# Last-pair schedule of the small per-pair steps, spare SBUF for the weighted products, and finer-grained waits before the gram, folded-weight and output matmuls

A Trainium2 kernel in raw Bass, reviewed for correctness before it was run.

## The reference

~~~python
import numpy as np
import jax
import jax.numpy as jnp
def _softmax(x, axis=-1):
    return jax.nn.softmax(x, axis=axis)
def _gelu(x):
    return jax.nn.gelu(x, approximate=True)
def _silu(x):
    return jax.nn.silu(x)
def _sigmoid(x):
    return jax.nn.sigmoid(x)
def _layernorm(x, axis=-1, eps=1e-05):
    m = jnp.mean(x, axis=axis, keepdims=True)
    v = jnp.var(x, axis=axis, keepdims=True)
    return (x - m) / jnp.sqrt(v + eps)
def _scatter_add(tgt, idx, src, axis=0):
    return tgt.at[idx].add(src)
def _segment_sum(src, seg, n):
    return jax.ops.segment_sum(src, seg, n)
kernel_name = 'mk_conv_preact_d1_conv_nchw384_r2_1af4f1'
def setup_inputs(seed: int=0):
    np.random.seed(seed)
    _w = jnp.asarray
    def _rec_inputs():
        import jax
        import jax.numpy as jnp
        _gk = jax.random.key(seed)
        x = -0.0003483 + 1 * jax.random.normal(jax.random.fold_in(_gk, 1), (16, 192, 48, 48), jnp.float32)
        return x
    x = _rec_inputs()
    def _L0_conv_setup():
        import jax, jax.numpy as jnp
        import numpy as np
        EPS = 1e-12
        key = jax.random.key(seed)
        k1, k2, k3 = jax.random.split(key, 3)
        b, c, H, W = (16, 192, 48, 48)
        heads = 8
        x = jax.random.normal(k1, (b, c, H, W), dtype=jnp.float32)
        w_qkv = jax.random.normal(k2, (c, 3 * c), dtype=jnp.float32) / np.sqrt(c)
        temperature = jnp.ones((1, heads, 1, 1), dtype=jnp.float32)
        w_out = jax.random.normal(k3, (c, c), dtype=jnp.float32) / np.sqrt(c)
        b_out = jnp.zeros((c,), dtype=jnp.float32)
        return {'x': x, 'w_qkv': w_qkv, 'temperature': temperature, 'w_out': w_out, 'b_out': b_out}
    _L0_conv_all = _L0_conv_setup()
    _L0_conv_in = {k: v for k, v in _L0_conv_all.items() if k in ('w_qkv', 'temperature', 'w_out', 'b_out')}
    del _L0_conv_all
    return {'x': x, 'L0_conv_w_qkv': _L0_conv_in['w_qkv'], 'L0_conv_temperature': _L0_conv_in['temperature'], 'L0_conv_w_out': _L0_conv_in['w_out'], 'L0_conv_b_out': _L0_conv_in['b_out']}
def reference(x, L0_conv_w_qkv, L0_conv_temperature, L0_conv_w_out, L0_conv_b_out):
    import jax
    import jax.numpy as jnp
    def _L0_conv_ref(x, w_qkv, temperature, w_out, b_out):
        import jax, jax.numpy as jnp
        import numpy as np
        EPS = 1e-12
        b, c, H, W = x.shape
        h = temperature.shape[1]
        d = c // h
        n = H * W
        xt = x.reshape(b, c, n).transpose(0, 2, 1)
        qkv = xt @ w_qkv
        q, k, v = jnp.split(qkv, 3, axis=-1)
        q = q.reshape(b, n, h, d).transpose(0, 2, 1, 3)
        k = k.reshape(b, n, h, d).transpose(0, 2, 3, 1)
        v = v.reshape(b, n, h, d).transpose(0, 2, 1, 3)
        q = q / jnp.maximum(jnp.sqrt(jnp.sum(q * q, axis=-2, keepdims=True)), EPS)
        k = k / jnp.maximum(jnp.sqrt(jnp.sum(k * k, axis=-1, keepdims=True)), EPS)
        k = k * temperature
        attn = jnp.einsum('bhpn,bhnq->bhpq', k, q)
        attn = jax.nn.softmax(attn, axis=-1)
        out = jnp.einsum('bhnp,bhpq->bhnq', v, attn)
        out = out.transpose(0, 2, 1, 3).reshape(b, n, c)
        out = out @ w_out + b_out
        out = out.transpose(0, 2, 1).reshape(b, c, H, W)
        return out
    def _gn(v, G=32, eps=1e-05):
        B_, C_, H_, W_ = v.shape
        g = v.reshape(B_, G, C_ // G, H_, W_)
        m = jnp.mean(g, axis=(2, 3, 4), keepdims=True)
        s = jnp.var(g, axis=(2, 3, 4), keepdims=True)
        return ((g - m) / jnp.sqrt(s + eps)).reshape(v.shape)
    def _ln_c(v, eps=1e-06):
        m = jnp.mean(v, axis=1, keepdims=True)
        s = jnp.var(v, axis=1, keepdims=True)
        return (v - m) / jnp.sqrt(s + eps)
    def _ln_t(v, eps=1e-05):
        m = jnp.mean(v, axis=-1, keepdims=True)
        s = jnp.var(v, axis=-1, keepdims=True)
        return (v - m) / jnp.sqrt(s + eps)
    def _to_tokens(v):
        B_, C_, H_, W_ = v.shape
        return v.reshape(B_, C_, H_ * W_).transpose(0, 2, 1)
    def _from_tokens(t, like):
        B_, C_, H_, W_ = like.shape
        return t.transpose(0, 2, 1).reshape(B_, C_, H_, W_)
    x = x + _L0_conv_ref(_gn(x), L0_conv_w_qkv, L0_conv_temperature, L0_conv_w_out, L0_conv_b_out)
    return x
_drawn_inputs = setup_inputs
def setup_inputs(seed=0):
    import zlib
    import numpy as np
    out = dict(_drawn_inputs(seed))
    spreads = {'L0_conv_temperature': (1.0, 0.2), 'L0_conv_b_out': (0.0, 0.1)}
    factors = {}
    for name, (base, spread) in spreads.items():
        noise = np.random.default_rng([zlib.crc32(name.encode()), seed]).standard_normal(out[name].shape)
        drawn = base * np.exp(spread * noise) if base else spread * noise
        out[name] = jnp.asarray(drawn.astype(out[name].dtype))
    for name, factor in factors.items():
        out[name] = (out[name] * factor).astype(out[name].dtype)
    return out
~~~

## The kernel before

This version passed the check below.

Parts that the change does not touch are left out, as marked.

~~~python
from contextlib import ExitStack
import numpy as np
import concourse.bass as bass
from concourse import mybir
ALU = mybir.AluOpType
ACT = mybir.ActivationFunctionType
F32 = mybir.dt.float32
F16 = mybir.dt.float16
BF16 = mybir.dt.bfloat16
AX_X = mybir.AxisListType.X
P = 128
HEADS = 8
CG = 6
GN_EPS = 1e-5
NORM_EPS = 1e-12
NX = 3
TOK_RING = 4
RING = 4
LOAD_LAG = 2
AHEAD = 3
XN_RING = 3
GN_COL = 400
X_SCALE = 1 / 8
M_SCALE = 8.0
W_SCALE = 16.0
A_SCALE = 16.0
NORM_FACTOR = W_SCALE * X_SCALE ** 2
LOGIT_FACTOR = NORM_FACTOR / (W_SCALE ** 2 * X_SCALE ** 2)
M_EVAC = M_SCALE / (W_SCALE ** 2 * A_SCALE)
G_C, G_HL, G_B = 192, 256, 448
PE_A = {0: ["flip"], 8: ["v"], 11: ["m"]}
PE_B = {0: ["gram"], 1: ["sums"], "in 4": ["w0"], "in 7": ["w1"], 11: ["scores"], 13: ["squares"]}
ACT_A = {0: ["h6"], 1: ["h7"], 3: ["x8"], 4: ["h8"], 6: ["exp"], 11: ["v"], 14: ["m"]}
ACT_B = ["x0", "x1", "x2", "h0", "h1", "t2", "t0", "t1", "h2", "x3", "h3", "p", "x4", "h4", "x5", "h5", "x6", "x7"]
POOL_B = ["power", 0, 1, 2, 3, 4, "norms", 5, 6, 7, 8]
VEC_A = {0: ["soft_in"], 3: ["soft_out"], 7: ["v"], 11: ["m0"], 13: ["m1"], 17: ["stats"]}
VEC_B = {0: ["gram"], 1: ["var"], 3: ["z"], 5: ["t2"], 7: ["t0", "t1"], 10: ["lo"], 13: ["norms"], 17: ["spread", "bn", "bn", "bn", "bn"]}
FIRST_PE_A = {17: ["sums"]}
FIRST_PE_B = {0: ["gram"], 2: ["w0"], 7: ["w1", "scores", "squares"]}
FIRST_ACT_A = {1: [6, 7], 2: [9], 3: [10], 4: [12], 5: [13], 6: [14]}
FIRST_ACT_B = ["h0", "h1", "x2", "h2", "t2", "t0", "t1", "x3", "p", "h3", "x4", "h4", "x5"]
FIRST_POOL_B = ["power", 0, 1, 2, 3, "norms", 4, 5, 6, 7, 8]
FIRST_VEC_A = {17: ["bn"] * 7 + ["stats"]}
FIRST_VEC_B = {0: ["var", "gram", "wm", "v0", "v1", "z", "t2", "t0"],
               1: ["t1", "lo", "bn", "norms", "wo", "spread", "bn", "bn", "bn"]}
FIRST_BN = (0, 2, 2, 2, 1)
BN_A = {1: 2, 5: 4, 9: 6, 11: 2}
BN_EARLY = 4
POOL_SECONDS = (3, 5)
BY_VECTOR_1 = 2
SECOND_PE_A = {3: ["flip"], 10: ["v"], 13: ["m"]}
SECOND_ACT_A = {0: ["h5"], 1: ["x6"], 2: ["h6"], 3: ["x7"], 4: ["h7"], 5: ["x8"], 6: ["exp"], 7: ["h8"], 12: ["v"], 15: ["m"]}
LAST_PE_A = {0: ["m"]}
LAST_PE_B = {0: ["gram"], 2: ["w0"], 3: ["w1"], 6: ["scores"], 7: ["squares"], 11: ["flip"], 16: ["v"]}
LAST_ACT_A = {0: ["m"]}
LAST_ACT_B = ["t2", "t0", "t1", "p", "exp", "v"]
LAST_POOL_B = ["norms"]
LAST_VEC_A = {0: ["m0", "m1"]}
LAST_VEC_B = {0: ["gram"], 2: ["z"], 3: ["t2", "t0", "t1"], 4: ["lo"], 6: ["norms"], 9: ["spread"], 11: ["soft_in"], 13: ["soft_out"], 15: ["v"]}
SUMS_AT = next(n for n, what in PE_B.items() if "sums" in what)
def preact_attention(nc, x, w_qkv, temperature, w_out, b_out, ident, ident16, groups, headmask, out):
    B, C, H, W = x.shape
    N = H * W
    D = C // HEADS
    C1 = C - P
    PAIRS = B // 2
    SLOTS = N // P
    HC = C // 2
    NH = HEADS // 2
    GROUPS = 3
    GW = N // GROUPS
    BW = GW // 2
    TILE = 3 * N
    ROWS = [(t, g) for g in range(GROUPS) for t in ((1, 0, 2) if g == 1 else (0, 2, 1))]
    OUTS = [(t, g * GW + k * BW) for t, g in ROWS for k in (0, 1)]
    NO = len(OUTS)
    CHUNKS = [(t, g) for g in range(GROUPS) for t in (0, 2, 1)]
    NC_ = len(CHUNKS)
    NB = N // BW
    MINIS = [(t, s) for s in range(NB) for t in (0, 2, 1)]
    FIRST = [(t, g) for t in (1, 0, 2) for g in range(GROUPS)]
    WHOLE = 12
    HIGH_BY_VECTOR = (8, 11)
    BY_POOL = [k for k, (t, s) in enumerate(MINIS) if t == 0 or (t == 2 and s in POOL_SECONDS)]
    BY_VECTOR = [k for k in range(len(MINIS)) if k not in BY_POOL]
    assert (SLOTS + NO) % RING == 0 and NO % RING == SLOTS % RING
    assert C == 192 and GW % P == 0 and SLOTS % 6 == 0 and PAIRS % 2 == 0
    x_d = x.rearrange("b c h w -> b c (h w)")
    o_d = out.rearrange("b c h w -> b c (h w)")
    with ExitStack() as ctx:
        def sb(name, shape, dt=F32):
            return ctx.enter_context(nc.sbuf_tensor(name, shape, dt))
        def sem(name):
            return ctx.enter_context(nc.semaphore(name))
# ... lines 95 to 97 left out
        hl = sb("hl", [P, 2, N], F16)
        xn = sb("xn", [P, XN_RING, GW])
        tok = sb("tok", [P, TOK_RING, 2, 384], F16)
        w0 = sb("w0", [P, 3 * C])
# ... lines 102 to 135 left out
        tq = sb("tq", [P, 3, 2, C], F16)
        pw16 = sb("pw16", [P, 3, 2, 2 * C + P - HC], F16)
        side = sb("side", [P, 3, 2], F16)
        n8 = sb("n8", [HC, 8])
# ... lines 140 to 147 left out
        vl = sb("vl", [HC, 2, 2 * C], F16)
        mh0 = sb("mh0", [P, 2, C], F16)
        ml0 = sb("ml0", [P, 2, C], F16)
        mh1 = sb("mh1", [P, 2, C], F16)
        ml1 = sb("ml1", [P, 3, P], F16)
        g_ps = ctx.enter_context(nc.psum_tensor("g_ps", [P, 2, 512], F32))
        s_ps = ctx.enter_context(nc.psum_tensor("s_ps", [P, 2, 512], F32))
        u_ps = ctx.enter_context(nc.psum_tensor("u_ps", [P, RING, 512], F32))
        z_ps = s_ps[:, 1, 0:C].bitcast(F16)
        def slot_ps(j):
            return u_ps[:, j % RING, 0:384].bitcast(F16)
        def slot_words(j):
            return u_ps[:, j % RING, 0:384]
        def block_ps(n):
            return u_ps[:, (SLOTS + n) % RING, 0:BW]
        qk_ps = s_ps[0:HC, 1, 0:2 * C].rearrange("p (b j c) -> p b j c", b=2, j=2)
        def t_ps(k):
            return g_ps[:, k, 0:2 * C] if k < 2 else s_ps[:, 0, 0:2 * C]
        n_ps = s_ps[:, 0, 5 * HC:5 * HC + 8]
        lz = s_ps[0:HC, 0, 4 * HC:5 * HC].rearrange("p (a d) -> p a d", a=4)
        ez = s_ps[0:HC, 1, 4 * HC:5 * HC].rearrange("p (a d) -> p a d", a=4)
        am = s_ps[0:HC, 1, 0:4 * HC].rearrange("p (a g d) -> p a g d", a=4, g=NH)
        def sums_ps(first):
            return s_ps[:, 1, GN_COL:GN_COL + 18] if first else u_ps[:, (SLOTS + SUMS_AT + 3) % RING, GN_COL:GN_COL + 18]
        c_group = sem("c_group")
        c_small = sem("c_small")
        c_in = sem("c_in")
        fills = sem("fills")
        wv_tr = sem("wv_tr")
        x_in = [[[sem(f"x_in{t}_{g}_{m}") for m in (0, 1)] for g in range(GROUPS)] for t in range(3)]
        stored = [[sem(f"stored{t}_{g}") for g in range(GROUPS)] for t in range(3)]
        hl_in = [sem(f"hl_in{g}") for g in range(GROUPS)]
        bn_done = sem("bn_done")
        aggr = sem("aggr")
# ... lines 182 to 205 left out
        gfull = sem("gfull")
        gh_ok = sem("gh_ok")
        gl_ok = sem("gl_ok")
        z_mm = sem("z_mm")
# ... lines 210 to 236 left out
        STAT, GVAR, NORM, SOFT, ATTN = 6, 4, 2, 5, 6
# ... lines 238 to 241 left out
        T_AT = (2, 3, 1)
# ... lines 243 to 265 left out
        def _(sp):
# ... lines 267 to 308 left out
            for q in range(NX):
# ... lines 310 to 313 left out
                if q == 1:
                    sp.dma_start(w0[:, :], w_qkv[0:P, :]).then_inc(c_in, 16)
                    sp.dma_start(w1[0:C1, :], w_qkv[P:C, :]).then_inc(c_in, 16)
                    sp.dma_start(w1[C1:P, :], w_qkv[P:C, :]).then_inc(c_in, 16)
                    sp.dma_start(wo[:, :, :], w_out.rearrange("(j p) c -> p j c", j=2)).then_inc(c_in, 16)
                if q == 2:
# ... lines 320 to 338 left out
            for t, g in ROWS:
                sp.wait_ge(stored[t][g], PAIRS * (32 if t == 1 else 16))
        @block.gpsimd
        def _(pool):
            def first_split():
                pool.wait_ge(norm, NORM)
                for n, k in enumerate(BY_POOL):
# ... lines 346 to 350 left out
                    pool.wait_ge(h0_ok, high_count(k))
                    nc.gpsimd.tensor_tensor(l_sb[:, 0, t, cols], at, h_sb[:, 0, t, cols], ALU.subtract).then_inc(l0_pool, 1)
            def lows(terms, base, length):
                ch = Chain(pool, low_ok, base, length)
# ... lines 355 to 368 left out
            def split(q, par, cs):
                for c in cs:
# ... lines 371 to 377 left out
                    nc.gpsimd.tensor_tensor(l_sb[:, par, t, cols], xn[:, c % XN_RING, :], h_sb[:, par, t, cols],
                                            ALU.subtract).then_inc(l_ok, 1)
            def group_power(q, par):
                pool.wait_ge(var_ok, q + 1)
# ... lines 382 to 415 left out
        def _(act):
# ... lines 417 to 439 left out
            def high_constants():
# ... lines 441 to 448 left out
                nc.scalar.mul(woh[:, :, 0:C], wo[:, :, :], W_SCALE)
                nc.scalar.mul(woh[:, :, C:C + P], wo[:, :, 0:P], W_SCALE).then_inc(high_ok, 1)
            def split(q, par, what):
                t, g = CHUNKS[int(str(what)[-1])]
# ... lines 453 to 458 left out
            def to_tok(q, j):
                act.wait_ge(tr_mm, q * SLOTS + j + 1)
                need(act, gram_mm, q * SLOTS + j + 1 - TOK_RING)
                nc.scalar.copy(tok[:, j % TOK_RING, :, :].rearrange("p b n -> p (b n)").bitcast(F32), slot_words(j)
                               ).then_inc(tok_a, 1)
            def exp(q):
                act.wait_ge(soft, (q + 1) * SOFT)
                nc.scalar.activation(ez[:, :, :], lz[:, :, :], ACT.Exp).then_inc(exp_ok, 1)
            def high_v(q):
                for b in (0, 1):
                    act.wait_ge(v_mm, 2 * q + b + 1)
                    nc.scalar.copy(vh[:, b, :], s_ps[0:HC, b, 0:2 * C]).then_inc(vh_ok, 1)
            def high_m(q):
                act.wait_ge(m_mm, 2 * q + 1)
                nc.scalar.mul(mh0[:, :, :].rearrange("p b c -> p (b c)"), s_ps[:, 0, 0:2 * C], M_EVAC).then_inc(mh_ok, 1)
                act.wait_ge(m_mm, 2 * q + 2)
                for b in (0, 1):
                    r = slice(C1 * b, C1 * b + C1)
                    ins = nc.scalar.mul(mh1[r, b, :], s_ps[r, 1, 0:C], M_EVAC)
                ins.then_inc(mh_ok, 1)
                act.wait_ge(mh_ok, 3 * q + 2)
                for b in (0, 1):
                    ins = nc.scalar.copy(mh1[C1 * (1 - b):C1 * (1 - b) + C1, b, :], mh1[C1 * b:C1 * b + C1, b, :])
                ins.then_inc(mh_ok, 1)
            def small_gram(q):
                act.wait_ge(gram_mm, (q + 1) * SLOTS)
                for b in (0, 1):
                    nc.scalar.copy(e16[:, b, :], g_ps[:, b, G_C:512]).then_inc(e_ok, 1)
            def high_gram(q):
                for b in (0, 1):
                    act.wait_ge(gfull, 2 * q + b + 1)
                    nc.scalar.copy(q16[:, b, 0, :], g_ps[:, b, 0:256]).then_inc(gh_ok, 1)
            def high_t(q, k):
                src = g_ps[:, k, :] if k < 2 else s_ps[:, 0, :]
                act.wait_ge(t_mm, 3 * q + T_AT[k])
                nc.scalar.copy(tq[:, k, 0, :], src[:, 0:C]).then_inc(th_ok, 1)
            def high_products(q):
                need(act, n_mm, q)
                for k in (2, 0, 1):
                    act.wait_ge(pw_ok, 3 * q + T_AT[k])
                    nc.scalar.copy(pw16[:, k, 0, 0:2 * C], t_ps(k)).then_inc(ph_ok, 1)
            small_steps = {"p": high_products, "t0": lambda q: high_t(q, 0), "t1": lambda q: high_t(q, 1), "t2": lambda q: high_t(q, 2),
                           "exp": exp, "v": high_v, "m": high_m}
            def of_chunk(what):
                return isinstance(what, int) or what[0] in "xh"
            def step(p, par=None, half=None):
                first = isinstance(p, int) and p < 0
                loop = not isinstance(p, int)
                par = p % 2 if not loop else par
                gram, small, norm_next = loop or p + 1 < PAIRS, not first, loop or p + 2 < PAIRS
                if first:
                    high_constants()
                    act.wait_ge(norm, NORM)
                    for k in range(6):
                        first_high(k)
                for j in range(SLOTS):
                    if gram:
                        to_tok(p + 1, j)
                    for what in hooks(p, FIRST_ACT_A, ACT_A, LAST_ACT_A, PAIRS - 1, SECOND_ACT_A).get(j, ()):
                        if first:
                            first_high(what)
                        elif of_chunk(what):
                            if gram:
                                split(p + 1, 1 - par, what)
                        elif small:
                            small_steps[what](p)
                if gram:
                    small_gram(p + 1)
                    high_gram(p + 1)
                for what in hooks(p, FIRST_ACT_B, ACT_B, LAST_ACT_B, PAIRS - 2):
                    if of_chunk(what):
                        if norm_next:
                            split(p + 2, par, what)
                    elif gram:
                        small_steps[what](p + 1)
            for_pairs(act, step)
        @block.vector
        def _(dve):
            V = nc.vector
            V.memset(minus_half[:, :], -0.5).then_inc(out_ok, NO)
            V.memset(wl1[C1:P, :], 0.0)
            V.memset(pw16[:, :, :, 2 * C:], 0.0)
            ones = ((0, slice(0, P), 0), (1, slice(0, P), 1), (2, slice(0, C1), 0), (2, slice(C1, P), 1))
            for k, rows, b in ones:
# ... lines 543 to 552 left out
            def out_weights():
                dve.wait_ge(high_ok, 1)
                for cols, n in ((slice(0, C), C), (slice(C, C + P), P)):
                    V.scalar_tensor_tensor(out=wol[:, :, cols], in0=wo[:, :, 0:n], scalar=W_SCALE, in1=woh[:, :, cols],
                                           op0=ALU.mult, op1=ALU.subtract).then_inc(wo_ok, 1)
            def mixed_weights():
                dve.wait_ge(high_ok, 1)
                for b in (0, 1):
                    r = slice(C1 * b, C1 * b + C1)
                    V.scalar_tensor_tensor(out=wml[r, b, :], in0=w1[r, qk], scalar=W_SCALE, in1=wmh[r, b, :],
                                           op0=ALU.mult, op1=ALU.subtract).then_inc(wm_ok, 1)
            def value_weights():
                dve.wait_ge(wv_tr, 1)
                wv_ps = u_ps[0:HC, RING - 1, 0:2 * C].rearrange("p (j c) -> p j c", j=2)
                V.tensor_scalar(wvh[:, :, :], wv_ps, W_SCALE, None, ALU.mult).then_inc(wv_ok, 1)
                dve.wait_ge(wv_ok, 1)
                V.scalar_tensor_tensor(out=wvl[:, :, :], in0=wv_ps, scalar=W_SCALE, in1=wvh[:, :, :],
                                       op0=ALU.mult, op1=ALU.subtract).then_inc(wv_ok, 1)
            def first_value(i):
                t, part = MINIS[BY_VECTOR[i]]
# ... lines 573 to 614 left out
            def group_variance(q, first):
# ... lines 616 to 625 left out
                V.tensor_scalar(gvar[:, :], gvar[:, :], GN_EPS, GN_EPS, ALU.add, ALU.max).then_inc(var_ok, 1)
            def norms(q):
                dve.wait_ge(n_mm, q + 1)
                V.tensor_scalar(n8[:, :], n_ps[0:HC, :], NORM_EPS ** 2 * NORM_FACTOR, None, ALU.max).then_inc(diag, 1)
            def spread(q):
                dve.wait_ge(r8_ok, q + 1)
                dve.wait_ge(s_mm, q + 1)
                V.tensor_tensor(qk_s[:, :, :].rearrange("p (b j) c -> p b j c", b=2), qk_ps,
                                r8[:, 4:8].rearrange("p (b j) -> p b j", b=2).unsqueeze(3).to_broadcast([HC, 2, 2, HC]),
                                ALU.mult).then_inc(qk_ok, 1)
            def softmax_in(q):
                dve.wait_ge(flip_mm, q + 1)
                dve.wait_ge(rk_ok, q + 1)
# ... lines 639 to 646 left out
            def softmax_out(q):
# ... lines 648 to 657 left out
                ch.then(V.tensor_copy(ax[:, 0, :, :, :], am))
                ch.then(V.tensor_tensor(ax[:, 1, :, :, :], am, ax[:, 0, :, :, :], ALU.subtract))
            def low_v(q):
                for b in (0, 1):
                    dve.wait_ge(vh_ok, 2 * q + b + 1)
                    V.tensor_tensor(vl[:, b, :], s_ps[0:HC, b, 0:2 * C], vh[:, b, :], ALU.subtract).then_inc(vl_ok, 1)
            def lowm(dst, src, hi):
                return V.scalar_tensor_tensor(out=dst, in0=src, scalar=M_EVAC, in1=hi, op0=ALU.mult, op1=ALU.subtract)
            def low_m0(q):
                dve.wait_ge(mh_ok, 3 * q + 1)
                lowm(ml0[:, :, :].rearrange("p b c -> p (b c)"), s_ps[:, 0, 0:2 * C],
                     mh0[:, :, :].rearrange("p b c -> p (b c)")).then_inc(ml_ok, 1)
            def low_m1(q):
                dve.wait_ge(mh_ok, 3 * q + 2)
                l1 = ml1[:, :, :].rearrange("p t c -> p (t c)")
                lowm(l1[0:C1, 0:C], s_ps[0:C1, 1, 0:C], mh1[0:C1, 0, :])
                lowm(l1[C1:P, C:2 * C], s_ps[C1:P, 1, 0:C], mh1[C1:P, 1, :]).then_inc(ml_ok, 1)
            def low_gram(q):
                for b in (0, 1):
                    dve.wait_ge(gh_ok, 2 * q + b + 1)
                    V.tensor_tensor(q16[:, b, 1, :], g_ps[:, b, 0:256], q16[:, b, 0, :], ALU.subtract
                                    ).then_inc(gl_ok, 1)
            def z_copy(q):
                dve.wait_ge(z_mm, q + 1)
                V.tensor_copy(z16[:, :, :].rearrange("p b c -> p (b c)"), z_ps).then_inc(z_ok, 1)
            def low_t(q, k):
                src = g_ps[:, k, :] if k < 2 else s_ps[:, 0, :]
                dve.wait_ge(th_ok, 3 * q + T_AT[k])
                V.tensor_tensor(tq[:, k, 1, :], src[:, 0:C], tq[:, k, 0, :], ALU.subtract).then_inc(tl_ok, 1)
                dve.wait_ge(tl_ok, 3 * q + T_AT[k])
                V.scalar_tensor_tensor(out=src[:, 0:2 * C], in0=src[:, 0:2 * C], scalar=W_SCALE, in1=(w1 if k == 2 else w0)[:, 0:2 * C],
                                       op0=ALU.mult, op1=ALU.mult).then_inc(pw_ok, 1)
            def low_products(q):
                for k in (2, 0, 1):
                    dve.wait_ge(ph_ok, 3 * q + T_AT[k])
                    V.tensor_tensor(pw16[:, k, 1, 0:2 * C], t_ps(k), pw16[:, k, 0, 0:2 * C], ALU.subtract).then_inc(pl_ok, 1)
            def result(q, n):
                (t, c), w = OUTS[n], BW
                dve.wait_ge(out_mm, q * NO + n + 1)
                xs = xcol(q, t, c, w)
                V.scalar_tensor_tensor(out=xs, in0=block_ps(n), scalar=bias[:, t:t + 1], in1=xs,
                                       op0=ALU.add, op1=ALU.add).then_inc(out_ok, 1)
            small_steps = {"gram": low_gram, "z": z_copy, "t0": lambda q: low_t(q, 0), "t1": lambda q: low_t(q, 1),
                           "t2": lambda q: low_t(q, 2), "lo": low_products, "norms": norms, "spread": spread, "soft_in": softmax_in,
                           "soft_out": softmax_out, "v": low_v, "m0": low_m0, "m1": low_m1}
            def step(p):
                first, gram, small, norm_next = p < 0, p + 1 < PAIRS, p >= 0, p + 2 < PAIRS
                now = [(p + 2, k) for k in range(0 if first else BN_EARLY, 3 * NB)] if norm_next else []
                later = [(p + 3, k) for k in range(BN_EARLY)] if p + 3 < PAIRS else []
                def pieces(todo, count):
                    for _ in range(count if todo else 0):
                        piece(*todo.pop(0))
                def norm_step(what):
                    if what == "var":
                        group_variance(p + 2, first)
                    else:
                        channel_stats(p + 2)
                if first:
                    order = [CHUNKS.index(chunk) * 2 + i for chunk in FIRST for i in (0, 1)]
                    for n, k in enumerate(order):
                        piece(0, k, n % NB == NB - 1)
                    channel_stats(0)
                    group_variance(0, True)
                    value_weights()
                    pieces(now, 4)
# ... lines 723 to 730 left out
                for j in range(SLOTS):
                    for what in hooks(p, FIRST_VEC_A, VEC_A, LAST_VEC_A, PAIRS - 1).get(j, ()):
                        if what == "stats":
                            if norm_next:
# ... lines 735 to 761 left out
        def _(pe):
            def mm(dst, lhs, rhs, start, stop=False):
                return nc.tensor.matmul(dst, lhs, rhs, start=start, stop=stop, skip_group_check=True)
            def transpose_wv():
# ... lines 766 to 783 left out
            def transposes(q, par, j):
# ... lines 785 to 798 left out
                bank = slot_ps(j).rearrange("p (b n) -> p b n", b=2)
                px = slice(P * j, P * j + P)
                for b in (0, 1):
                    nc.tensor.transpose(bank[:, b, 0:P], h_sb[:, par, 2 * b, px], id16[:, :])
                    nc.tensor.transpose(bank[:, b, 256:384], l_sb[:, par, 2 * b, px], id16[:, :])
                nc.tensor.transpose(bank[:, :, P:P + C1], h_sb[:, par, 1, px], id16[:, :])
                nc.tensor.transpose(bank[:, :, P + C1:P + 2 * C1], l_sb[:, par, 1, px], id16[:, :]).then_inc(tr_mm, 1)
            def gram(q, j):
                in_tok(q, j)
                if j == 0:
                    need(pe, tl_ok, 3 * q)
                    need(pe, pl_ok, 3 * q)
                first, end = j == 0, j == SLOTS - 1
                for b in (0, 1):
                    s = tok[:, j % TOK_RING, b, :]
                    bank = g_ps[:, b, :]
                    mm(bank.rearrange("p (r c) -> p r c", r=2)[:, :, 0:C], s[:, 0:P], s[:, 0:384], first)
                    mm(bank[:, G_C:G_C + C1], s[:, P:256], s[:, P:C], False)
                    last = mm(bank[:, G_B:G_B + C1], s[:, 256:384], s[:, P:C], False)
                last.then_inc(gram_mm, 1)
            def finish_gram(q):
                def wide(bank, e, end):
                    mm(bank[:, 0:P], e[:, 128:256], id16[:, :], False)
                    mm(bank[:, 0:P], id16[:, :], e[:, 128:256], False)
                    mm(bank[:, P:C], id16[:, :], e[:, 64:128], False)
                    return mm(bank[:, P:C], id16[:, :], e[:, 256:320], False, end)
                def corner(bank, e, end):
                    mm(bank[0:C1, G_C:G_C + C1], e[C1:P, 0:C1], id16[C1:P, C1:P], False)
                    return mm(bank[0:C1, G_C:G_C + C1], id16[C1:P, C1:P], e[C1:P, 0:C1], False, end)
                for b, parts_ in ((0, (wide, corner)), (1, (corner, wide))):
                    pe.wait_ge(e_ok, 2 * q + b + 1)
                    parts_[0](g_ps[:, b, :], e16[:, b, :], False)
                    parts_[1](g_ps[:, b, :], e16[:, b, :], True).then_inc(gfull, 1)
            def gram_weights(q, ready):
                z = z16
                if q == 0:
                    if not ready:
                        pe.wait_ge(high_ok, 1)
                    pe.wait_ge(low_ok, 4 if ready else 2)
                if not ready:
                    pe.wait_ge(gl_ok, 2 * q + 2)
                else:
                    pe.wait_ge(z_ok, q + 1)
                def whole_rows():
                    for b in (0, 1):
                        dst = g_ps[:, b, 0:2 * C]
                        hi, lo = (q16[:, b, i, 0:P] for i in (0, 1))
                        if not ready:
                            mm(dst, hi, wh0[:, :], True)
                            mm(dst, hi, wl0[:, :], False)
                            mm(dst, lo, wh0[:, :], False)
                        else:
                            mm(dst, z[:, b, 0:P], wh1[:, :], False)
                            mm(dst, z[:, b, 0:P], wl1[:, :], False, True).then_inc(t_mm, 1)
                def shared_rows():
                    if not ready:
                        need(pe, ml_ok, 2 * q)
                    for k in (range(3, 5) if ready else range(3)):
                        for b in (0, 1):
                            dst = s_ps[C1 * b:C1 * b + C1, 0, 0:2 * C]
                            hi, lo = (q16[:, b, i, P:C] for i in (0, 1))
                            lhs, rhs = ((hi, wh0), (hi, wl0), (lo, wh0), (z[:, b, P:C], wh1), (z[:, b, P:C], wl1))[k]
                            last = mm(dst, lhs, rhs[:, :], k == 0, k == 4)
                    if ready:
                        last.then_inc(t_mm, 1)
                if ready:
                    shared_rows()
                    whole_rows()
                    return
                whole_rows()
                shared_rows()
                if q == 0:
                    pe.wait_ge(gstep, GVAR + 1)
                corners = [(b, i, slice(C1 * i, C1 * i + C1)) for b in (0, 1) for i in (0, 1)]
                for b, i, rows in corners:
                    nc.tensor.transpose(z_ps[rows, C * b:C * b + P], q16[:, b, i, P:C], id16[:, :])
                for b, i, rows in corners:
                    last = nc.tensor.transpose(z_ps[rows, C * b + P:C * b + C], q16[0:C1, b, i, C:256], id16[0:C1, 0:C1])
                last.then_inc(z_mm, 1)
            def scores(q):
                pe.wait_ge(tl_ok, 3 * q + 3)
                if q == 0:
                    pe.wait_ge(wm_ok, 2)
                for b in (0, 1):
                    for j in (0, 1):
                        qc = slice(HC * j, HC * j + HC)
                        kc = slice(C + HC * j, C + HC * j + HC)
                        terms = [(tq[:, b, 0, qc], wh0[:, kc]), (tq[:, b, 1, qc], wh0[:, kc]), (tq[:, b, 0, qc], wl0[:, kc]),
                                 (tq[:, 2, 0, qc], wmh[:, b, kc]), (tq[:, 2, 1, qc], wmh[:, b, kc]),
# ... lines 888 to 890 left out
                last.then_inc(s_mm, 1)
            def squares(q):
                pe.wait_ge(pl_ok, 3 * q + 3)
                for a in range(4):
                    c = C - C * (a // 2) + HC * (a % 2)
                    terms = [(pw16[:, k, i, c:c + P], side[:, k, :]) for k in range(3) for i in (0, 1)]
                    dst = n_ps.rearrange("p (s b j) -> p s j b", s=2, b=2)[:, a // 2, a % 2, :]
                    for k, (lhs, one) in enumerate(terms):
                        last = mm(dst, lhs, one, k == 0, k == len(terms) - 1)
                last.then_inc(n_mm, 1)
            def flip(q):
                pe.wait_ge(qk_ok, q + 1)
                for a in range(4):
                    last = nc.tensor.transpose(s_ps[0:HC, 0, HC * a:HC * a + HC], qk_s[:, a, :], id32[0:HC, 0:HC])
                last.then_inc(flip_mm, 1)
            def attn_values(q):
                pe.wait_ge(attn, (q + 1) * ATTN)
                for b in (0, 1):
                    for j in (0, 1):
                        a_hi, a_lo = (ax[:, i, 2 * b + j, :, :].rearrange("p g d -> p (g d)") for i in (0, 1))
                        dst = s_ps[0:HC, b, C * j:C * j + C]
                        mm(dst, a_hi, wvh[:, j, :], True)
                        mm(dst, a_hi, wvl[:, j, :], False)
                        last = mm(dst, a_lo, wvh[:, j, :], False, True)
                    last.then_inc(v_mm, 1)
            def folded_weights(q):
                pe.wait_ge(vl_ok, 2 * q + 2)
                if q == 0:
                    pe.wait_ge(wo_ok, 2)
                for b in (0, 1):
                    for j in (0, 1):
                        c0 = C * j
                        dst = s_ps[:, 0, C * b:C * b + C]
                        mm(dst, vh[:, b, c0:c0 + P], woh[:, j, 0:C], j == 0)
                        mm(dst, vh[:, b, c0:c0 + P], wol[:, j, 0:C], False)
                        last = mm(dst, vl[:, b, c0:c0 + P], woh[:, j, 0:C], False, j == 1)
                last.then_inc(m_mm, 1)
                for j in (0, 1):
                    for k in range(3):
                        for b in (0, 1):
                            v, wo = ((vh, woh), (vh, wol), (vl, woh))[k]
                            last = mm(s_ps[C1 * b:C1 * b + C1, 1, 0:C], v[:, b, C * j + P:C * j + C],
                                      wo[:, j, P * b:P * b + C], j == 0 and k == 0, j == 1 and k == 2)
                last.then_inc(m_mm, 1)
            def result(q, par, n, sums, between):
                (t, c), w = OUTS[n], BW
                h, l = (a[:, par, :, :] for a in (h_sb, l_sb))
                def bank_free(n):
                    if n >= RING:
                        pe.wait_ge(out_ok, (q + 1) * NO + n - RING + 1)
                    elif isinstance(q, int) and q == PAIRS - 1:
                        pe.wait_ge(out_ok, q * NO + NO - RING + (n + SLOTS) % RING + 1)
                def lower_weights(n, start):
                    at = OUTS[n][1]
                    return mm(block_ps(n), ml1[:, 1, :], h[:, 1, at:at + w], start, not start)
                def two_halves(start):
                    dst = block_ps(n)
                    for b in (0, 1):
                        mm(dst[C1 * b:C1 * b + C1, :], mh1[:, b, P - P * b:C - P * b], hl[:, b, c:c + w], start)
                    for k, (m, a) in enumerate(((mh0, h), (mh0, l), (ml0, h))):
                        for b in (0, 1):
                            last = mm(dst[C1 * b:C1 * b + C1, :], m[:, b, P:C], a[:, 2 * b, c:c + w], False,
                                      k == 2 and not start)
                    return last
                if n == 0:
                    pe.wait_ge(ml_ok, 2 * q + 2)
                    pe.wait_ge(mh_ok, 3 * q + 3)
                if n != 5:
                    bank_free(n)
                if n % (NO // GROUPS) == 0:
                    pe.wait_ge(hl_in[n // (NO // GROUPS)], (q + 1) * 64)
                if t != 1:
                    b, dst, x = t // 2, block_ps(n), slice(c, c + w)
                    mm(dst, mh0[:, b, 0:P], h[:, t, x], True)
                    mm(dst, mh0[:, b, 0:P], l[:, t, x], False)
                    mm(dst, mh1[:, b, C1 * b:C1 * b + P], hl[:, b, x], False)
                    mm(dst, ml0[:, b, 0:P], h[:, t, x], False)
                    mm(dst, ml1[:, t, :], h[:, 1, x], False, True).then_inc(out_mm, 1)
                elif n in (4, 16):
                    if sums:
                        pe.wait_ge(gstep, (q + 2) * GVAR + 1)
                    lower_weights(n, True)
                    if n == 4:
                        bank_free(n + 1)
                        lower_weights(n + 1, True)
                    between()
                    two_halves(False).then_inc(out_mm, 1)
                elif n == 5:
                    two_halves(False).then_inc(out_mm, 1)
                elif n == 17:
                    two_halves(True)
                    lower_weights(n, False).then_inc(out_mm, 1)
                else:
                    two_halves(True)
                    if n == 7:
                        between()
                        for k in (6, 7):
                            lower_weights(k, False).then_inc(out_mm, 1)
            small_steps = {"gram": finish_gram, "w0": lambda q: gram_weights(q, False),
                           "w1": lambda q: gram_weights(q, True), "scores": scores, "squares": squares, "flip": flip,
                           "v": attn_values, "m": folded_weights}
            def step(p, par=None, half=None):
                first = isinstance(p, int) and p < 0
                loop = not isinstance(p, int)
                par = p % 2 if not loop else par
                if first:
                    pe.wait_ge(c_group, 48)
                    group_sums(0, True)
                    transpose_wv()
                more, small, norm_next = loop or p + 1 < PAIRS, not first, loop or p + 2 < PAIRS
                if more:
                    for j in range(AHEAD):
# ... lines 1003 to 1041 left out
_INS = ['x', 'L0_conv_w_qkv', 'L0_conv_temperature', 'L0_conv_w_out', 'L0_conv_b_out']
_OUTS = [((16, 192, 48, 48), 'float32')]
def kernel(**inputs):
# ... lines 1045 to 1052 left out
    for name, a in given.items():
        arrays[f"in_{name}_dram"] = a
        args.append(nc.dram_tensor(f"in_{name}_dram", a.shape, _mybir.dt.from_np(a.dtype), kind="ExternalInput").ap())
    for i, (shape, dtype) in enumerate(_OUTS):
        dt = _mybir.dt.from_np(_np.dtype(dtype))
        args.append(nc.dram_tensor(f"out_{i}_dram", shape, dt, kind="ExternalOutput").ap())
# ... lines 1059 to 1063 left out
~~~

## The change

The change shortens the critical chain at the end of the run, where no later pair hides the small steps. For the last pair the weighted products go to the idle `xn` buffer instead of overwriting PSUM, so `weighted_t` no longer waits for `low_t`, and squares and norms start earlier. The tensor engine also starts sooner. `gram_weights` begins on the high half of the gram, `folded_weights` waits batch half by batch half, and the last pair's first four output blocks issue their `mh0` matmuls before `mh1` and the low parts are ready.

~~~diff
--- before.py
+++ after.py
@@ -50,14 +50,14 @@
 BY_VECTOR_1 = 2
 SECOND_PE_A = {3: ["flip"], 10: ["v"], 13: ["m"]}
 SECOND_ACT_A = {0: ["h5"], 1: ["x6"], 2: ["h6"], 3: ["x7"], 4: ["h7"], 5: ["x8"], 6: ["exp"], 7: ["h8"], 12: ["v"], 15: ["m"]}
 LAST_PE_A = {0: ["m"]}
-LAST_PE_B = {0: ["gram"], 2: ["w0"], 3: ["w1"], 6: ["scores"], 7: ["squares"], 11: ["flip"], 16: ["v"]}
+LAST_PE_B = {0: ["gram"], 1: ["w0"], 2: ["w1"], 6: ["squares"], 7: ["scores"], 9: ["flip"], 15: ["v"]}
 LAST_ACT_A = {0: ["m"]}
-LAST_ACT_B = ["t2", "t0", "t1", "p", "exp", "v"]
+LAST_ACT_B = ["t2", "p", "t0", "t1", "exp", "v"]
 LAST_POOL_B = ["norms"]
 LAST_VEC_A = {0: ["m0", "m1"]}
-LAST_VEC_B = {0: ["gram"], 2: ["z"], 3: ["t2", "t0", "t1"], 4: ["lo"], 6: ["norms"], 9: ["spread"], 11: ["soft_in"], 13: ["soft_out"], 15: ["v"]}
+LAST_VEC_B = {0: ["gram"], 1: ["z"], 2: ["y2", "y0", "y1", "lo"], 3: ["l2", "l0", "l1", "norms"], 6: ["spread"], 9: ["soft_in"], 11: ["soft_out"], 14: ["v"]}
 SUMS_AT = next(n for n, what in PE_B.items() if "sums" in what)
 def preact_attention(nc, x, w_qkv, temperature, w_out, b_out, ident, ident16, groups, headmask, out):
     B, C, H, W = x.shape
     N = H * W
@@ -162,8 +162,10 @@
             return u_ps[:, (SLOTS + n) % RING, 0:BW]
         qk_ps = s_ps[0:HC, 1, 0:2 * C].rearrange("p (b j c) -> p b j c", b=2, j=2)
         def t_ps(k):
             return g_ps[:, k, 0:2 * C] if k < 2 else s_ps[:, 0, 0:2 * C]
+        def products(q, k):
+            return xn[:, k, 0:2 * C] if q == PAIRS - 1 else t_ps(k)
         n_ps = s_ps[:, 0, 5 * HC:5 * HC + 8]
         lz = s_ps[0:HC, 0, 4 * HC:5 * HC].rearrange("p (a d) -> p a d", a=4)
         ez = s_ps[0:HC, 1, 4 * HC:5 * HC].rearrange("p (a d) -> p a d", a=4)
         am = s_ps[0:HC, 1, 0:4 * HC].rearrange("p (a g d) -> p a g d", a=4, g=NH)
@@ -495,9 +497,9 @@
             def high_products(q):
                 need(act, n_mm, q)
                 for k in (2, 0, 1):
                     act.wait_ge(pw_ok, 3 * q + T_AT[k])
-                    nc.scalar.copy(pw16[:, k, 0, 0:2 * C], t_ps(k)).then_inc(ph_ok, 1)
+                    nc.scalar.copy(pw16[:, k, 0, 0:2 * C], products(q, k)).then_inc(ph_ok, 1)
             small_steps = {"p": high_products, "t0": lambda q: high_t(q, 0), "t1": lambda q: high_t(q, 1), "t2": lambda q: high_t(q, 2),
                            "exp": exp, "v": high_v, "m": high_m}
             def of_chunk(what):
                 return isinstance(what, int) or what[0] in "xh"
@@ -683,23 +685,29 @@
             def low_t(q, k):
                 src = g_ps[:, k, :] if k < 2 else s_ps[:, 0, :]
                 dve.wait_ge(th_ok, 3 * q + T_AT[k])
                 V.tensor_tensor(tq[:, k, 1, :], src[:, 0:C], tq[:, k, 0, :], ALU.subtract).then_inc(tl_ok, 1)
-                dve.wait_ge(tl_ok, 3 * q + T_AT[k])
-                V.scalar_tensor_tensor(out=src[:, 0:2 * C], in0=src[:, 0:2 * C], scalar=W_SCALE, in1=(w1 if k == 2 else w0)[:, 0:2 * C],
+                if q < PAIRS - 1:
+                    dve.wait_ge(tl_ok, 3 * q + T_AT[k])
+                    weighted_t(q, k)
+            def weighted_t(q, k):
+                dve.wait_ge(t_mm, 3 * q + T_AT[k])
+                V.scalar_tensor_tensor(out=products(q, k), in0=t_ps(k), scalar=W_SCALE, in1=(w1 if k == 2 else w0)[:, 0:2 * C],
                                        op0=ALU.mult, op1=ALU.mult).then_inc(pw_ok, 1)
             def low_products(q):
                 for k in (2, 0, 1):
                     dve.wait_ge(ph_ok, 3 * q + T_AT[k])
-                    V.tensor_tensor(pw16[:, k, 1, 0:2 * C], t_ps(k), pw16[:, k, 0, 0:2 * C], ALU.subtract).then_inc(pl_ok, 1)
+                    V.tensor_tensor(pw16[:, k, 1, 0:2 * C], products(q, k), pw16[:, k, 0, 0:2 * C], ALU.subtract).then_inc(pl_ok, 1)
             def result(q, n):
                 (t, c), w = OUTS[n], BW
                 dve.wait_ge(out_mm, q * NO + n + 1)
                 xs = xcol(q, t, c, w)
                 V.scalar_tensor_tensor(out=xs, in0=block_ps(n), scalar=bias[:, t:t + 1], in1=xs,
                                        op0=ALU.add, op1=ALU.add).then_inc(out_ok, 1)
             small_steps = {"gram": low_gram, "z": z_copy, "t0": lambda q: low_t(q, 0), "t1": lambda q: low_t(q, 1),
-                           "t2": lambda q: low_t(q, 2), "lo": low_products, "norms": norms, "spread": spread, "soft_in": softmax_in,
+                           "t2": lambda q: low_t(q, 2), "l0": lambda q: low_t(q, 0), "l1": lambda q: low_t(q, 1),
+                           "l2": lambda q: low_t(q, 2), "y0": lambda q: weighted_t(q, 0), "y1": lambda q: weighted_t(q, 1),
+                           "y2": lambda q: weighted_t(q, 2), "lo": low_products, "norms": norms, "spread": spread, "soft_in": softmax_in,
                            "soft_out": softmax_out, "v": low_v, "m0": low_m0, "m1": low_m1}
             def step(p):
                 first, gram, small, norm_next = p < 0, p + 1 < PAIRS, p >= 0, p + 2 < PAIRS
                 now = [(p + 2, k) for k in range(0 if first else BN_EARLY, 3 * NB)] if norm_next else []
@@ -835,9 +843,9 @@
                     if not ready:
                         pe.wait_ge(high_ok, 1)
                     pe.wait_ge(low_ok, 4 if ready else 2)
                 if not ready:
-                    pe.wait_ge(gl_ok, 2 * q + 2)
+                    pe.wait_ge(gh_ok, 2 * q + 2)
                 else:
                     pe.wait_ge(z_ok, q + 1)
                 def whole_rows():
                     for b in (0, 1):
@@ -845,8 +853,9 @@
                         hi, lo = (q16[:, b, i, 0:P] for i in (0, 1))
                         if not ready:
                             mm(dst, hi, wh0[:, :], True)
                             mm(dst, hi, wl0[:, :], False)
+                            pe.wait_ge(gl_ok, 2 * q + b + 1)
                             mm(dst, lo, wh0[:, :], False)
                         else:
                             mm(dst, z[:, b, 0:P], wh1[:, :], False)
                             mm(dst, z[:, b, 0:P], wl1[:, :], False, True).then_inc(t_mm, 1)
@@ -913,12 +922,12 @@
                         mm(dst, a_hi, wvl[:, j, :], False)
                         last = mm(dst, a_lo, wvh[:, j, :], False, True)
                     last.then_inc(v_mm, 1)
             def folded_weights(q):
-                pe.wait_ge(vl_ok, 2 * q + 2)
                 if q == 0:
                     pe.wait_ge(wo_ok, 2)
                 for b in (0, 1):
+                    pe.wait_ge(vl_ok, 2 * q + b + 1)
                     for j in (0, 1):
                         c0 = C * j
                         dst = s_ps[:, 0, C * b:C * b + C]
                         mm(dst, vh[:, b, c0:c0 + P], woh[:, j, 0:C], j == 0)
@@ -951,19 +960,30 @@
                         for b in (0, 1):
                             last = mm(dst[C1 * b:C1 * b + C1, :], m[:, b, P:C], a[:, 2 * b, c:c + w], False,
                                       k == 2 and not start)
                     return last
+                def high_rows(n):
+                    t, c = OUTS[n]
+                    x = slice(c, c + w)
+                    mm(block_ps(n), mh0[:, t // 2, 0:P], h[:, t, x], True)
+                    mm(block_ps(n), mh0[:, t // 2, 0:P], l[:, t, x], False)
+                in_front = RING if q == PAIRS - 1 else 0
                 if n == 0:
+                    if in_front:
+                        pe.wait_ge(mh_ok, 3 * q + 1)
+                    for k in range(in_front):
+                        bank_free(k)
+                        high_rows(k)
+                    pe.wait_ge(mh_ok, 3 * q + 3)
                     pe.wait_ge(ml_ok, 2 * q + 2)
-                    pe.wait_ge(mh_ok, 3 * q + 3)
-                if n != 5:
+                if n != 5 and n >= in_front:
                     bank_free(n)
                 if n % (NO // GROUPS) == 0:
                     pe.wait_ge(hl_in[n // (NO // GROUPS)], (q + 1) * 64)
                 if t != 1:
                     b, dst, x = t // 2, block_ps(n), slice(c, c + w)
-                    mm(dst, mh0[:, b, 0:P], h[:, t, x], True)
-                    mm(dst, mh0[:, b, 0:P], l[:, t, x], False)
+                    if n >= in_front:
+                        high_rows(n)
                     mm(dst, mh1[:, b, C1 * b:C1 * b + P], hl[:, b, x], False)
                     mm(dst, ml0[:, b, 0:P], h[:, t, x], False)
                     mm(dst, ml1[:, t, :], h[:, 1, x], False, True).then_inc(out_mm, 1)
                 elif n in (4, 16):
~~~

## The check

The check is the build for the chip, then a run in the instruction-level simulator with its race detector on. The run must end, and the outputs must be finite and agree with the reference within bounds. The ways it can end:

A. it passes
B. a data race: two accesses to the same memory (SBUF, PSUM or DRAM) that nothing orders, a PSUM bank conflict among them
C. a semaphore race: a wait that different increments can meet, or an increment or clear that is not ordered with a wait and can change what the wait sees
D. deadlock or hang: instructions wait on each other for ever, whether the build finds the cycle, the simulator stops, or the run times out
E. NaN or inf turns up in an output or on the way
F. wrong values: finite, but they differ from the reference by more than the check allows
G. a read of memory that was never written or still holds another tile's data, or an access out of bounds
H. the build refuses the kernel: no space, an operand or instruction that the hardware rules do not allow, or a check of the builder such as low-precision accumulation
I. the chip stops the program with an error

## The review, before the run

**`gram_weights` against `low_gram` (highest risk).** The entry wait changes from `pe.wait_ge(gl_ok, 2 * q + 2)` to `pe.wait_ge(gh_ok, 2 * q + 2)`. The `gl_ok` wait now sits after two matmuls.

Those matmuls write `dst = g_ps[:, b, 0:2 * C]`, with `start` on the first. The vector engine computes the low half with `V.tensor_tensor(q16[:, b, 1, :], g_ps[:, b, 0:256], q16[:, b, 0, :], ALU.subtract)`. Columns 0:256 of bank `b` are therefore both its source and part of the destination.

The old wait did two jobs: it said `lo` was ready, and it said the gram in PSUM had been read. The new position keeps only the first. `gh_ok` comes from ScalarE and says nothing about the VectorE read, which itself starts only after `gh_ok`.

Other ordering, trip by trip:
- Middle pairs run `w0` at "in 4". Result 4 has passed `bank_free(4)` and `bank_free(5)`, so VectorE has finished result 1, which follows hook 0 "gram". These look covered by `out_ok`.
- Pair 0 (p = -1) runs no results. PE waits for `high_ok`, `low_ok >= 2` and `gh_ok >= 2`, then writes bank 0. VectorE runs "var" before "gram", so its read may be late. `gstep` is awaited only after `whole_rows`. Nothing visible orders the read.
- For b = 1, PE waits for `gl_ok >= 1`, the b = 0 half, then starts bank 1 at once. The bank 1 read needs `gh_ok >= 2` and may be running.
- The last pair has `w0` at step 1. Results 0 and 1 of pair 6 take no `out_ok` wait, so it is exposed too.

This is a write-after-read race on identical bytes, and it is also a bank conflict. If timing let it through, the low gram would be wrong.

**`squares` against `l2`.** In the last pair VectorE runs `lo` before `l2`. `squares` waits only for `pl_ok`, then writes `n_ps` in bank 0 of `s_ps`. `l2` still reads `s_ps[:, 0, 0:C]`. PE's step 6 is held only by result 2, while `l2` is in hook 3. This is a second unordered pair in one bank. Previously the `low_t` reads preceded `lo`.

**`y2` against ScalarE `t2`.** Both wait only for `t_mm` and read bank 0 of `s_ps`. The Trainium skill's PSUM page counts read against read in one bank and quadrant as a collision.

**`xn` as scratch.** 384 of 768 fp32 columns, three slots: it fits. The last split of pair 7 ends in phase A of p = 6. PE transposes consume all of `h_sb` and `l_sb`, presumably behind `h_ok` and `l_ok` in the hidden lines. VectorE then waits for `t_mm`, so the reuse is ordered.

**Counts.** `T_AT = (2, 3, 1)` matches the 2, 0, 1 order of y, l, t and p. `t_mm`, `th_ok`, `tl_ok`, `pw_ok`, `ph_ok` and `pl_ok` still rise by 3 per pair.

**`q == PAIRS - 1` with a loop value.** ScalarE's and PE's `step` allow for a loop value of `p`, so `q` may not be an int. Unguarded `if q == 0` already built, so it does not raise.

**`folded_weights`.** After `vl_ok` 2q+1, PE writes bank 0 only, already read by both engines; bank 1 is written after 2q+2. Safe.

**`in_front`.** Blocks 0..3 are t = 0, 0, 2, 2, so `high_rows` indexes properly. `bank_free` for q = 7 asks for 143, 144, 141 and 142, the previous users of banks 2, 3, 0 and 1. The open groups lie in different banks. Safe.

**Deadlock.** VectorE `norms` at 3 waits for `squares` at PE step 6; result 6 needs only results 0..2. `spread`, flip and v also clear. No cycle found.

Least trust: the moved `gl_ok` wait in `whole_rows`.

A 3%, B 88%, C 1%, D 1%, E 1%, F 4%, G 0.5%, H 1%, I 0.5%
Forecast: B.

## The result

The version failed with a data race.

~~~text
PsumBankConflict: PSUM bank conflict (core 0): PE WRITE(g_ps) and the earlier DVE READ(g_ps) both use PSUM bank 0, partitions 0-31, and nothing orders them: the earlier instruction is DVE instruction #110 and engine PE is only synchronized with DVE instructions through #103. Two engines may not access one 2048-byte PSUM bank within the same 32-partition quadrant at the same time, reads included and whether or not their bytes overlap (here partitions 0-127 on DVE and 0-127 on PE): the bank is one single-ported RAM per partition and the hardware does not arbitrate. On trn2 the NEFF runs to completion and NRT reports TRAINIUM_NC_ERROR_TYPE_PSUM_COLLISION (NRT_EXEC_COMPLETED_WITH_ERR, code 1004), a colliding read can return corrupted data and a colliding Activation or DVE write is mostly dropped; measured for every pairing of a PE write, an Activation read or write and a DVE read or write in one block, clean across quadrants and across banks. Order the two with a semaphore wait, or put them on different banks. (neuron-cc's scheduler fences such pairs, in a pass concourse does not run; Tile serializes the accesses to each PSUM bank.)
Prior Instruction I-1957 : DVE TensorTensor wait:S[gh_ok]>=1 out=[dt.float16@q16_set+256:[[1024, 128], [1, 256]]] in=[dt.float32@g_ps_set:[[1024, 128], [1, 256]], dt.float16@q16_set:[[1024, 128], [1, 256]]] op=AluOpType.subtract  update:S[gl_ok]++1
Current Instruction I-3402 :  PE Matmult wait:S[gh_ok]>=2 out=[dt.float32@g_ps_set:[[1024, 128], [1, 384]]] in=[dt.float16@wh0_set:[[384, 128], [1, 384]], dt.float16@q16_set:[[1024, 128], [1, 128]]] start_tensor_calc=True stop_tensor_calc=False tile_size=(128, 128) tile_position=(0, 0) 
~~~

## The repair

A later version passed the same check. Against the failing version:

~~~diff
--- before.py
+++ after.py
@@ -47,22 +47,22 @@
 BN_A = {1: 2, 5: 4, 9: 6, 11: 2}
 BN_EARLY = 4
 POOL_SECONDS = (3, 5)
 BY_VECTOR_1 = 2
 SECOND_PE_A = {3: ["flip"], 10: ["v"], 13: ["m"]}
 SECOND_ACT_A = {0: ["h5"], 1: ["x6"], 2: ["h6"], 3: ["x7"], 4: ["h7"], 5: ["x8"], 6: ["exp"], 7: ["h8"], 12: ["v"], 15: ["m"]}
 LAST_PE_A = {0: ["m"]}
 LAST_PE_B = {0: ["gram"], 1: ["w0"], 2: ["w1"], 6: ["squares"], 7: ["scores"], 9: ["flip"], 15: ["v"]}
 LAST_ACT_A = {0: ["m"]}
-LAST_ACT_B = ["t2", "p", "t0", "t1", "exp", "v"]
+LAST_ACT_B = ["t2", "t0", "t1", "p", "exp", "v"]
 LAST_POOL_B = ["norms"]
 LAST_VEC_A = {0: ["m0", "m1"]}
-LAST_VEC_B = {0: ["gram"], 1: ["z"], 2: ["y2", "y0", "y1", "lo"], 3: ["l2", "l0", "l1", "norms"], 6: ["spread"], 9: ["soft_in"], 11: ["soft_out"], 14: ["v"]}
+LAST_VEC_B = {0: ["gram"], 1: ["z"], 2: ["y2", "y0", "y1", "l2", "lo"], 3: ["l0", "l1", "norms"], 6: ["spread"], 9: ["soft_in"], 11: ["soft_out"], 14: ["v"]}
 SUMS_AT = next(n for n, what in PE_B.items() if "sums" in what)
 def preact_attention(nc, x, w_qkv, temperature, w_out, b_out, ident, ident16, groups, headmask, out):
     B, C, H, W = x.shape
     N = H * W
     D = C // HEADS
     C1 = C - P
     PAIRS = B // 2
     SLOTS = N // P
     HC = C // 2
@@ -684,19 +684,19 @@
                 V.tensor_copy(z16[:, :, :].rearrange("p b c -> p (b c)"), z_ps).then_inc(z_ok, 1)
             def low_t(q, k):
                 src = g_ps[:, k, :] if k < 2 else s_ps[:, 0, :]
                 dve.wait_ge(th_ok, 3 * q + T_AT[k])
                 V.tensor_tensor(tq[:, k, 1, :], src[:, 0:C], tq[:, k, 0, :], ALU.subtract).then_inc(tl_ok, 1)
                 if q < PAIRS - 1:
                     dve.wait_ge(tl_ok, 3 * q + T_AT[k])
                     weighted_t(q, k)
             def weighted_t(q, k):
-                dve.wait_ge(t_mm, 3 * q + T_AT[k])
+                dve.wait_ge(th_ok, 3 * q + T_AT[k])
                 V.scalar_tensor_tensor(out=products(q, k), in0=t_ps(k), scalar=W_SCALE, in1=(w1 if k == 2 else w0)[:, 0:2 * C],
                                        op0=ALU.mult, op1=ALU.mult).then_inc(pw_ok, 1)
             def low_products(q):
                 for k in (2, 0, 1):
                     dve.wait_ge(ph_ok, 3 * q + T_AT[k])
                     V.tensor_tensor(pw16[:, k, 1, 0:2 * C], products(q, k), pw16[:, k, 0, 0:2 * C], ALU.subtract).then_inc(pl_ok, 1)
             def result(q, n):
                 (t, c), w = OUTS[n], BW
                 dve.wait_ge(out_mm, q * NO + n + 1)
@@ -837,30 +837,28 @@
                     pe.wait_ge(e_ok, 2 * q + b + 1)
                     parts_[0](g_ps[:, b, :], e16[:, b, :], False)
                     parts_[1](g_ps[:, b, :], e16[:, b, :], True).then_inc(gfull, 1)
             def gram_weights(q, ready):
                 z = z16
                 if q == 0:
                     if not ready:
                         pe.wait_ge(high_ok, 1)
                     pe.wait_ge(low_ok, 4 if ready else 2)
-                if not ready:
-                    pe.wait_ge(gh_ok, 2 * q + 2)
-                else:
+                if ready:
                     pe.wait_ge(z_ok, q + 1)
                 def whole_rows():
                     for b in (0, 1):
                         dst = g_ps[:, b, 0:2 * C]
                         hi, lo = (q16[:, b, i, 0:P] for i in (0, 1))
                         if not ready:
+                            pe.wait_ge(gl_ok, 2 * q + b + 1)
                             mm(dst, hi, wh0[:, :], True)
                             mm(dst, hi, wl0[:, :], False)
-                            pe.wait_ge(gl_ok, 2 * q + b + 1)
                             mm(dst, lo, wh0[:, :], False)
                         else:
                             mm(dst, z[:, b, 0:P], wh1[:, :], False)
                             mm(dst, z[:, b, 0:P], wl1[:, :], False, True).then_inc(t_mm, 1)
                 def shared_rows():
                     if not ready:
                         need(pe, ml_ok, 2 * q)
                     for k in (range(3, 5) if ready else range(3)):
                         for b in (0, 1):
~~~

## Which parts matter

Each of these was run through the same check:

- the repair without its part at lines 846 to 848 (from `if not ready:`) of the failing version: passed the check
- only the part of the repair at lines 846 to 848 (from `if not ready:`) of the failing version: failed with a data race ("PsumBankConflict: PSUM bank conflict (core 0): Activation READ(g_ps) and the earlier PE WRITE(g_ps) both use PSUM bank 0, partitions 0-31, and nothing orders them: the earlier instruction is PE instruction #248 and engine Activation is only synchronized with PE instructions through #240. Two engines may not access one 2048-byte PSUM bank within the same 32-partition quadrant at the same time, reads included and whether or not their bytes overlap (here partitions 0-127 on PE and 0-127 on Activation): the bank is one single-ported RAM per partition and the")
- only the part of the repair at lines 855 to 857 (from `mm(dst, hi, wh0[:, :], True)`) of the failing version: failed with a data race ("PsumBankConflict: PSUM bank conflict (core 0): Activation READ(s_ps) and the earlier DVE READ(s_ps) both use PSUM bank 2, partitions 0-31, and nothing orders them: the earlier instruction is DVE instruction #644 and engine Activation is only synchronized with DVE instructions through #642. Two engines may not access one 2048-byte PSUM bank within the same 32-partition quadrant at the same time, reads included and whether or not their bytes overlap (here partitions 0-127 on DVE and 0-127 on Activation): the bank is one single-ported RAM per partition and ")
- the repair without its part at lines 56 to 59 (from `LAST_ACT_B = ["t2", "p", "t0", "t1", "exp", "v"]`) of the failing version: deadlocked ("DeadlockException: Deadlock detected! / simulate(): machine quiescent with 65 timeline(s) still parked — deadlock: /   core 0 I-1750: parked on SemWait { wait: SyncWait { sync_type: semaphore, id: 171, ant_name: Some("pw_ok"), wait_mode: sem_ge_imm, wait_value: Some(23), wait_reg: None }, receive_overhead_ns: 8 }")
- the repair without its part at lines 693 to 693 (from `dve.wait_ge(t_mm, 3 * q + T_AT[k])`) of the failing version: failed with a data race ("PsumBankConflict: PSUM bank conflict (core 0): Activation READ(s_ps) and the earlier DVE READ(s_ps) both use PSUM bank 2, partitions 0-31, and nothing orders them: the earlier instruction is DVE instruction #644 and engine Activation is only synchronized with DVE instructions through #642. Two engines may not access one 2048-byte PSUM bank within the same 32-partition quadrant at the same time, reads included and whether or not their bytes overlap (here partitions 0-127 on DVE and 0-127 on Activation): the bank is one single-ported RAM per partition and ")
- the repair without its part at lines 855 to 857 (from `mm(dst, hi, wh0[:, :], True)`) of the failing version: failed with a data race ("PsumBankConflict: PSUM bank conflict (core 0): Activation READ(g_ps) and the earlier PE WRITE(g_ps) both use PSUM bank 0, partitions 0-31, and nothing orders them: the earlier instruction is PE instruction #248 and engine Activation is only synchronized with PE instructions through #240. Two engines may not access one 2048-byte PSUM bank within the same 32-partition quadrant at the same time, reads included and whether or not their bytes overlap (here partitions 0-127 on PE and 0-127 on Activation): the bank is one single-ported RAM per partition and the")

## Why

**The fault.** In `gram_weights`, the wait `pe.wait_ge(gl_ok, 2 * q + 2)` at entry became `pe.wait_ge(gh_ok, 2 * q + 2)`. A wait `pe.wait_ge(gl_ok, 2 * q + b + 1)` was added only after `mm(dst, hi, wh0[:, :], True)` and `mm(dst, hi, wl0[:, :], False)`. Both of those matmuls write `g_ps[:, b, 0:2 * C]`, which is columns 0:384 of bank `b`.

`low_gram` computes `V.tensor_tensor(q16[:, b, 1, :], g_ps[:, b, 0:256], q16[:, b, 0, :], ALU.subtract)`. Its PSUM source lies inside those 384 columns. Its increment of `gl_ok` was the only visible signal to the tensor engine in this step that VectorE had finished reading the gram. `gh_ok` is raised by ScalarE's `high_gram` and starts that VectorE read rather than ending it.

The message shows pair 0. With q = 0, PE waits for `gh_ok` >= 2, while the VectorE instruction with b = 0 waits for `gh_ok` >= 1 and raises `gl_ok`. Once ScalarE has made both copies, either engine may go first. PE was known to be synchronized with VectorE only through #103, and the read is #110. This is a write after read on the same bytes as well as a bank conflict.

**What the repair does.** The part at lines 855 to 857 puts the `gl_ok` wait in front of the first matmul of each bank. `low_gram` waits for `gh_ok` at 2q + b + 1 before it raises `gl_ok`. So `gl_ok` at 2q + b + 1 covers both engines' reads of bank `b`. That cures this fault rather than silencing the check, and bank 0 can still start before bank 1 has been read.

The part at lines 846 to 848 drops the `gh_ok` wait at entry. The repair without it passed, so it is redundant. Alone, or in the repair without lines 855 to 857, the first matmul has neither `gh_ok` nor `gl_ok` before it, and ScalarE's read of `g_ps` races with the PE write.

**A second fault stood behind the first.** With only lines 855 to 857 repaired, the check stopped at a ScalarE read against a VectorE read of `s_ps`, PSUM bank 2. That fits "y2" against "t2" in the last pair: `weighted_t` waited for `t_mm`, as `high_t` does, so both could read one bank together. Line 693 makes `weighted_t` wait for `th_ok`, which `high_t` raises after its read. Without line 693 the same message came back.

That wait needs `LAST_ACT_B` back in the order it had before the change. In the failing version's list ScalarE reaches "p" before "t0". "p" takes k = 2 and then waits for `pw_ok` >= 3·7 + 2 = 23, the value in the deadlock message. "y0" supplies that increment but waits for `th_ok` >= 23, which "t0" raises later in ScalarE's own order.

**Not settled.** The same part also moves "l2" before "lo", which puts VectorE's read of `s_ps` bank 0 ahead of the `pl_ok` that `squares` awaits. No run separates this move from the `LAST_ACT_B` order, so whether the old order would have raced is not run. Nor is it shown whether later pairs, the last one among them, were exposed to the `low_gram` race. Other parts of the change, among them the early `high_rows`, the per-half `vl_ok` wait and the `xn` scratch, stay in the version that passed.

## On a chip

Yes, if the two overlap in time: the Trainium skill's PSUM page says that a TensorE write beside a VectorE read in one bank and quadrant raises `PSUM_COLLISION` with status 1004, and that colliding reads mostly return wrong data. Even without an overlap in the same cycle, if the matmul goes first it overwrites the gram that `low_gram` still has to subtract from, and the low half would then be wrong.

## The review in hindsight

The review was right and named the line. The deciding step was "The old wait did two jobs: it said `lo` was ready, and it said the gram in PSUM had been read", together with the overlap of columns 0:256 and the matmul's destination. It also picked pair 0 as an exposed trip, which is the trip the counts in the message give.

Its paragraph on "y2" against ScalarE "t2" was borne out as well: that conflict appeared as soon as the first fault alone was repaired, and line 693 was needed to remove it. Its suspicion of `squares` against "l2" stays open. The repair reorders that pair, but no run isolates it. Its statement that the last pair was exposed to the `low_gram` race is likewise not run.

## What to carry to other kernels

When a wait is moved or swapped for an earlier signal, list everything the old wait ordered: the operand it made ready, and also the reads of the buffer that the next instruction overwrites. A signal that starts a reader does not tell a writer that the reader has finished. When a step is split so that two engines can start from the same producer, check whether both read one PSUM bank, since read against read also conflicts. A wait added to separate them can close a cycle with an engine's own program order, as `th_ok` did with "p" ahead of "t0".
